# A change to a kernel

A Trainium2 kernel in raw Bass. Each change is traced through the code before it is run; then its result is given, and at the end why.

## The inputs

From the reference program:

~~~python
kernel_name = 'mk_vit_tower_postln_d1_tok_img256_r4_26732d'
~~~

The reference program's inputs, by name, type and shape:

~~~text
x: float32 [2, 64, 128, 64]
L0_tok_W: float32 [64, 1152]
L0_attn_Wq: float32 [64, 64]
L0_attn_bq: float32 [64]
L0_attn_Wk: float32 [64, 64]
L0_attn_bk: float32 [64]
L0_attn_Wv: float32 [64, 64]
L0_attn_bv: float32 [64]
L0_ffn_Wg: float32 [64, 8]
L0_ffn_bg: float32 [8]
L0_ffn_W1: float32 [8, 64, 128]
L0_ffn_b1: float32 [8, 128]
L0_ffn_W2: float32 [8, 128, 64]
L0_ffn_b2: float32 [8, 64]
~~~

## The kernel

This version passes the check below. Parts that the changes do not touch are left out, as marked.

~~~python
from contextlib import ExitStack
import numpy as np
import concourse.bass as bass
from concourse import mybir
F32 = mybir.dt.float32
F32R = mybir.dt.float32r
I32 = mybir.dt.int32
ALU = mybir.AluOpType
ACT = mybir.ActivationFunctionType
AX_X = mybir.AxisListType.X
P = 128
B, C, T, V = 2, 64, 128, 64
PATCH, STRIDE = 16, 8
NPATCH = T // STRIDE
NFREQ = PATCH // 2 + 1
NCOEF = 2 * NFREQ
D = 64
S = V * NPATCH
E, H = 8, 128
OI, O2 = 4, D // 4
TILES = S // P
NT = B * TILES
G = NT // 4
EPS = 1e-5
BIG = float(2.0 ** 60)
RSQRT_MAGIC = float(0x5F3759DF)
NEWTON = 3
PA_ID, PA_II, PA_WQ, PA_WK, PA_WV = 0, 128, 192, 320, 448
PA_BV, PA_BQ, PA_BK = 576, 704, 705
# ... lines 30 to 35 stand in the diff
            return ctx.enter_context(nc.sbuf_tensor(name, shape, dt))
        def sem(name):
            return ctx.enter_context(nc.semaphore(name))
        x_sb = sb("x_sb", [P, B, NPATCH, 4, V])
        tok_sb = sb("tok_sb", [OI * NCOEF, O2 * C + 72])
        attn_sb = sb("attn_sb", [P, PA_N])
        ffn_sb = sb("ffn_sb", [P, PB_N])
        tokw = sb("tokw", [P, 4, 2 * D])
        tokw_pad = sb("tokw_pad", [P, D])
        emb2 = sb("emb2", [P, B, TILES, V, 2])
        q_st = sb("q_st", [P, B, S], F32R)
        k_hi = sb("k_hi", [P, B, S], F32R)
        k_lo = sb("k_lo", [P, B, S], F32R)
        ve = sb("ve", [P, NT, 2 * D])
        prob = sb("prob", [P, 2, S])
        prob_t = sb("prob_t", [P, 2, TILES, 512])
        neg_max = sb("neg_max", [P, NT])
# ... lines 53 to 74 stand in the diff
        wg_hi = sb("wg_hi", [P, E], F32R)
        wg_lo = sb("wg_lo", [P, E], F32R)
        w1_hi = sb("w1_hi", [P, E, H], F32R)
        w1_lo = sb("w1_lo", [P, E, H], F32R)
# ... lines 79 to 88 stand in the diff
        ld_ffn = sem("ld_ffn")
        st_out = sem("st_out")
        wbuild = sem("wbuild")
        tokw_ready = sem("tokw_ready")
        tok_done = sem("tok_done")
# ... lines 94 to 121 stand in the diff
        consts = sem("consts")
        pre_done = sem("pre_done")
        hid_ready = sem("hid_ready")
        down_done = sem("down_done")
        ffn_ready = sem("ffn_ready")
        y_done = sem("y_done")
        fin_ready = sem("fin_ready")
        dchain = sem("dchain")
        pchain = sem("pchain")
        tok_w = tok_sb[:, 0:O2 * C].rearrange("p (o c) -> p o c", c=C)
        dft = tok_sb[:, O2 * C:O2 * C + 72].rearrange("p (q n) -> p q n", q=2)
        ident = attn_sb[:, PA_ID:PA_ID + P]
        twin = attn_sb[:, PA_II:PA_II + D]
        wq2 = attn_sb[:, PA_WQ:PA_WQ + P]
        wk2 = attn_sb[:, PA_WK:PA_WK + P]
        wv_i = attn_sb[:, PA_WV:PA_WV + P]
        bv_0 = attn_sb[:, PA_BV:PA_BV + P]
        bq = attn_sb[:, PA_BQ:PA_BQ + 1]
        bk = attn_sb[:, PA_BK:PA_BK + 1]
        wg2 = attn_sb[:, PA_WG:PA_WG + E]
        bg = attn_sb[:, PA_BG:PA_BG + E]
        before = attn_sb[:, PA_LT:PA_LT + E * E]
        w1_raw = ffn_sb[:, PB_W1:PB_W1 + E * H].rearrange("p (e h) -> p e h", e=E)
        w1b_raw = ffn_sb[:, PB_W1B:PB_W1B + E * H].rearrange("p (e h) -> p e h", e=E)
        w2 = ffn_sb[:, PB_W2:PB_W2 + E * D].rearrange("p (e d) -> p e d", e=E)
        b2_raw = ffn_sb[:, PB_B2:PB_B2 + D]
        wq_s = sb("wq_s", [P, P])
        bq_s = sb("bq_s", [P, 1])
        block = ctx.enter_context(nc.Block())
        @block.sync
        def _(sp):
            sp.dma_start(tok_sb[:, :], tok_pack).then_inc(ld_tok, 16)
            xv = x.rearrange("b c (m q r) v -> b q c m (r v)", q=2, r=4)
            for k in range(4):
                b, m = k // 2, 8 * (k % 2)
                for q in range(2):
                    sp.dma_start(x_sb[q * C:(q + 1) * C, b, m:m + 8, :, :].rearrange("c m r v -> c m (r v)"),
                                 xv[b, q, :, m:m + 8, :]).then_inc(ld_x[k], 16)
                if k == 1:
                    sp.dma_start(attn_sb[:, :], attn_pack).then_inc(ld_attn, 16)
            sp.dma_start(ffn_sb[:, :], ffn_pack).then_inc(ld_ffn, 16)
            ov = out.rearrange("b (p j) d -> b p j d", j=TILES)
            for g in range(G):
                sp.wait_ge(fin_ready, g + 1)
                sp.dma_start(ov[g // 2, :, 4 * (g % 2):4 * (g % 2) + 4, :], fin[:, g, :, :]).then_inc(st_out, 16)
            sp.wait_ge(st_out, 16 * G)
        @block.tensor
        def _(pe):
            pe.wait_ge(ld_tok, 16)
            for hb in range(2):
                for i in range(8):
                    for q in range(2):
                        last = nc.tensor.matmul(bank[hb][q * C:(q + 1) * C, 36 * i:36 * i + 36],
# ... lines 175 to 203 stand in the diff
                    ks = slice(512 * half, 512 * half + 512)
                    dst = quad[:, 2 * (t % 2) + half, :]
                    nc.tensor.matmul(dst, q_st[:, b, P * j:P * j + P], k_hi[:, b, ks], start=True, stop=False)
                    last = nc.tensor.matmul(dst, q_st[:, b, P * j:P * j + P], k_lo[:, b, ks], start=False, stop=True)
                last.then_inc(scores, 1)
# ... lines 209 to 227 stand in the diff
                    kb = 2 * i + half
# ... lines 229 to 282 stand in the diff
                    pe.wait_ge(xm_ready, g + 1)
                if u >= 2:
                    pe.wait_ge(hid_ready, u - 1)
                for half in range(2):
                    e = 2 * i + half
                    dst = quad[:, 2 * (u % 2) + half, :]
                    nc.tensor.matmul(dst, w1_hi[:, e, :], xs[:, g, :], start=True, stop=False)
                    last = nc.tensor.matmul(dst, w1_lo[:, e, :], xm[:, g, :], start=False, stop=True)
                last.then_inc(pre_done, 1)
            def down(u):
                g, i = u // 4, u % 4
# ... lines 294 to 327 stand in the diff
            wv = bank[1][:, 0:288].rearrange("p (o i n) -> p i n o", i=OI, n=9)
            for half in range(2):
                dst = tokw[:, :, D * half:D * half + D].rearrange("p r (i o) -> p i r o", i=OI)[:, :, :, 8:16]
                nc.scalar.copy(dst, wv[:, :, 4 * half:4 * half + 4, :]).then_inc(tokw_ready, 1)
            nc.scalar.copy(tokw_pad[:, :].rearrange("p (i o) -> p i o", i=OI)[:, :, 8:16], wv[:, :, 8, :])\
                .then_inc(tokw_ready, 1)
# ... lines 334 to 364 stand in the diff
                    act.wait_ge(ctx_tok, g - 1)
                nc.scalar.copy(ctx_t[:, g % 2, :], PV).then_inc(ctx_ready, 1)
# ... lines 367 to 372 stand in the diff
                    act.wait_ge(down_done, u - 1)
                nc.scalar.activation(hid[:, u % 2, :, :], quad[:, 2 * (u % 2):2 * (u % 2) + 2, :],
                                     ACT.Gelu).then_inc(hid_ready, 1)
            def ffn_copy(g):
# ... lines 377 to 407 stand in the diff
            chain = [0]
            def link(ins):
                chain[0] += 1
                ins.then_inc(dchain, 1)
                dve.wait_ge(dchain, chain[0])
            dve.wait_ge(wbuild, 1)
            wv = bank[0][:, 0:288].rearrange("p (o i n) -> p i n o", i=OI, n=9)
            for half in range(2):
                dst = tokw[:, :, D * half:D * half + D].rearrange("p r (i o) -> p i r o", i=OI)[:, :, :, 0:8]
                last = nc.vector.tensor_copy(dst, wv[:, :, 4 * half:4 * half + 4, :])
            last = nc.vector.tensor_copy(tokw_pad[:, :].rearrange("p (i o) -> p i o", i=OI)[:, :, 0:8], wv[:, :, 8, :])
            last.then_inc(tokw_ready, 1)
# ... lines 420 to 542 stand in the diff
            def link(ins):
                chain[0] += 1
                ins.then_inc(pchain, 1)
                pool.wait_ge(pchain, chain[0])
# ... lines 547 to 556 stand in the diff
            link(nc.gpsimd.tensor_copy(w1_hi[:, :, :], w1_raw))
            link(nc.gpsimd.tensor_tensor(b2_r[96:P, :], b2_raw[96:P, :], b2_r[96:P, :].bitcast(F32), ALU.subtract))
            link(nc.gpsimd.tensor_tensor(w1_lo[96:P, :, :], w1b_raw[96:P, :, :], w1_lo[96:P, :, :].bitcast(F32), ALU.subtract))
            nc.gpsimd.tensor_tensor(w1_lo[0:D, :, :], w1b_raw[0:D, :, :], w1_hi[0:D, :, :].bitcast(F32), ALU.subtract)\
# ... lines 561 to 602 stand in the diff
    coef = np.concatenate([np.cos(angle), -np.sin(angle)], 0) / np.sqrt(PATCH)
    cols = np.zeros((OI, NCOEF, 2, OI, 9))
    for i in range(OI):
        for q in range(2):
            for h in range(2):
                cols[i, :, q, i, 4 * h:4 * h + 4] = coef[:, 8 * h + 4 * q:8 * h + 4 * q + 4]
        cols[i, :, 1, i, 8] = coef[:, 8:16].sum(1)
    return cols.reshape(OI * NCOEF, 2 * OI * 9).astype(np.float32)
def kernel(**inputs):
    import concourse.bacc as bacc
    from concourse.bass_utils import run_bass_kernel_spmd
    a = {n.removeprefix("L0_"): np.ascontiguousarray(v) for n, v in inputs.items()}
    f4 = np.float32
    w = a["tok_W"].reshape(OI, O2, NCOEF, C).transpose(0, 2, 1, 3).reshape(OI * NCOEF, O2 * C)
    tok_pack = np.concatenate([w, dft_columns()], 1)
    eye = np.eye(D, dtype=f4)
    before = np.tile(np.tril(np.ones((E, E), f4), -1).reshape(1, E * E), (P, 1))
# ... lines 620 to 624 left out
    for at, m in ((PA_WQ, a["attn_Wq"]), (PA_WK, a["attn_Wk"])):
        attn_pack[:, at:at + P] = np.concatenate([two(m), two(m)], 1)
# ... lines 627 to 630 left out
    attn_pack[:, PA_WG:PA_WG + E] = two(a["ffn_Wg"])
    attn_pack[:, PA_BG:PA_BG + E] = rows(a["ffn_bg"])
    attn_pack[:, PA_LT:PA_LT + E * E] = before
    ffn_pack = np.zeros((P, PB_N), f4)
    w1 = a["ffn_W1"].transpose(1, 0, 2).reshape(D, E * H)
    ffn_pack[:, PB_W1:PB_W1 + E * H] = two(w1)
    ffn_pack[0:D, PB_W1B:PB_W1B + E * H] = w1
    off = np.zeros((E, E, H), f4)
    off[np.arange(E), np.arange(E), :] = -BIG
    for low in (0, R_LOW):
        ffn_pack[R_OFF + low:R_OFF + low + E, PB_W1B:PB_W1B + E * H] = off.reshape(E, E * H)
        ffn_pack[R_ONE + low, PB_W1B:PB_W1B + E * H] = a["ffn_b1"].reshape(-1)
        ffn_pack[R_SEL + low:R_SEL + low + E, PB_B2:PB_B2 + D] = a["ffn_b2"]
    ffn_pack[:, PB_W2:PB_W2 + E * D] = a["ffn_W2"].transpose(1, 0, 2).reshape(H, E * D)
# ... lines 645 to 651 left out
~~~

## The check

Each version is built for the chip and then run in the instruction-level simulator with its race detector on. The run must end, and the outputs must be finite and agree with the reference within bounds. A version can fail by a data race, a semaphore race, a deadlock, NaN or inf, wrong values, a read of memory that it has not written, or a refusal by the build. The simulator fills memory that was never written with NaN and refuses most reads of bytes that still belong to an earlier tile.

## Change 1, to the kernel above

~~~diff
--- before.py
+++ after.py
@@ -30,6 +30,11 @@
 PA_WG, PA_BG, PA_LT, PA_N = 706, 714, 722, 786
 PB_W1, PB_W1B, PB_W2, PB_B2, PB_N = 0, 1024, 2048, 2560, 2624
 R_OFF, R_ONE, R_SEL, R_LOW = 64, 72, 73, 32
+TOK_BANK = (2, 3, 0, 1)
+PAD_BANK = (7, 6)
+STEPS = 2 * NT
+POST_PE = ((8, 0), (10, 1), (11, 2), (13, 3))
+FFN_OUT = NT + 5
 def vit_layer(nc, x, tok_pack, attn_pack, ffn_pack, out):
     with ExitStack() as ctx:
         def sb(name, shape, dt=F32):
@@ -53,22 +58,19 @@
         row_sum = sb("row_sum", [P, NT])
         row_inv = sb("row_inv", [P, NT])
         ctx_t = sb("ctx_t", [P, 2, 512])
-        res1 = sb("res1", [P, 2, 4, D])
+        res1 = sb("res1", [P, 4, D])
         h1 = sb("h1", [P, NT, D])
-        res2 = sb("res2", [P, 2, 4, D])
+        res2 = sb("res2", [P, 4, D])
         fin = sb("fin", [P, G, 4, D])
-        bst = sb("bst", [P, 2, 4, 6])
-        mv = sb("mv", [P, 2, 4, 2])
-        nw = sb("nw", [P, 2, 4, 4])
-        bst2 = sb("bst2", [P, 4, 6])
-        mv2 = sb("mv2", [P, 4, 2])
-        nw2 = sb("nw2", [P, 4, 4])
+        bst = sb("bst", [P, 4, 6])
+        mv = sb("mv", [P, 4, 2])
+        nw = sb("nw", [P, 4, 4])
         hl = sb("hl", [P, 2, 4, P])
         hm = sb("hm", [P, 2, 4, P])
-        gate = sb("gate", [P, 2, 4, E])
-        cmp_a = sb("cmp_a", [P, 4, E, E])
-        cmp_b = sb("cmp_b", [P, 4, E, E])
-        cmp_c = sb("cmp_c", [P, 4, E, E])
+        gate = sb("gate", [P, 4, E])
+        ahead = sb("ahead", [P, 4, E, E])
+        tied = sb("tied", [P, 4, E * E])
+        beaten = sb("beaten", [P, 4, E * E])
         rank = sb("rank", [P, 4, E])
         xs = sb("xs", [P, G, 512], F32R)
         xm = sb("xm", [P, G, 512], F32R)
@@ -79,10 +81,13 @@
         b2_r = sb("b2_r", [P, D], F32R)
         hid = sb("hid", [P, 2, 2, 512])
         ffn_t = sb("ffn_t", [P, 2, 512])
-        bank = [ctx.enter_context(nc.psum_tensor(f"bank{i}", [P, 512], F32)) for i in range(4, 8)]
-        quad = ctx.enter_context(nc.psum_tensor("quad", [P, 4, 512], F32))
-        bank = [quad[:, i, :] for i in range(4)] + [t[:, :] for t in bank]
-        PT_A, PT_B, PV, MISC = bank[4], bank[5], bank[6], bank[7]
+        ps = ctx.enter_context(nc.psum_tensor("ps", [P, 8, 512], F32))
+        bank = [ps[:, i, :] for i in range(8)]
+        quad = ps[:, 0:4, :]
+        turned = ps[:, 4:6, :]
+        proj_banks = ((4, 5, 2, 3, 7, 4), (5, 6, 7, 4, 5, 6))
+        PV, MISC = bank[6], bank[7]
+        DOWN = (bank[4], bank[5])
         ld_tok = sem("ld_tok")
         ld_x = [sem(f"ld_x{i}") for i in range(4)]
         ld_attn = sem("ld_attn")
@@ -94,28 +99,29 @@
         pad_done = sem("pad_done")
         emb_a = sem("emb_a")
         emb_b = sem("emb_b")
-        proj = sem("proj")
+        proj_qk = sem("proj_qk")
+        proj_v = sem("proj_v")
+        scaled = sem("scaled")
+        res2_ready = sem("res2_ready")
         qk_act = sem("qk_act")
         qk_dve = sem("qk_dve")
         ve_ready = sem("ve_ready")
         scores = sem("scores")
         maxed = sem("maxed")
         expd = sem("expd")
-        pt_a = sem("pt_a")
-        pt_b = sem("pt_b")
-        ptc_a = sem("ptc_a")
-        ptc_b = sem("ptc_b")
+        pt_done = sem("pt_done")
+        pt_ready = sem("pt_ready")
         pv_done = sem("pv_done")
         ctx_ready = sem("ctx_ready")
         ctx_tok = sem("ctx_tok")
         res1_ready = sem("res1_ready")
-        mv1 = sem("mv1")
+        h_high = sem("h_high")
+        h1_ready = sem("h1_ready")
         h_split = sem("h_split")
         hl_t = sem("hl_t")
         xs_ready = sem("xs_ready")
         gates = sem("gates")
-        gates_sb = sem("gates_sb")
-        hm_ready = sem("hm_ready")
+        mask_ready = sem("mask_ready")
         hm_t = sem("hm_t")
         xm_ready = sem("xm_ready")
         ffnw = sem("ffnw")
@@ -175,29 +181,30 @@
                                                 tok_w[:, 8 * hb + i, :], dft[:, q, :], start=True, stop=True)
                 last.then_inc(wbuild, 1)
             pe.wait_ge(tokw_ready, 4)
-            def tokens(k, dst):
-                b, m = k // 2, 8 * (k % 2)
+            def tokens(k):
+                b, m, dst = k // 2, 8 * (k % 2), bank[TOK_BANK[k]]
                 pe.wait_ge(ld_x[k], 32)
                 for r in range(4):
                     last = nc.tensor.matmul(dst, tokw[:, r, :], x_sb[:, b, m:m + 8, r, :], start=(r == 0), stop=(r == 3))
                 last.then_inc(tok_done, 1)
                 if k % 2:
-                    nc.tensor.matmul(MISC[C:P, 0:V], tokw_pad[:, :], x_sb[:, b, NPATCH - 1, 3, :],
+                    nc.tensor.matmul(bank[PAD_BANK[b]][C:P, 0:V], tokw_pad[:, :], x_sb[:, b, NPATCH - 1, 3, :],
                                      start=True, stop=True).then_inc(pad_done, 1)
-            def project(b, order):
+            def project_qk(b):
                 pe.wait_ge(emb_a, 2 * (b + 1))
                 pe.wait_ge(emb_b, 2 * (b + 1))
                 e2 = emb2[:, b, :, :, :].rearrange("p j v n -> p (j v n)")
                 for half in range(2):
-                    for w, dst in ((wq_s, order[2 * half]), (wk2, order[2 * half + 1])):
-                        nc.tensor.matmul(dst, w[:, :], e2[:, 512 * half:512 * half + 512],
-                                         start=True, stop=True).then_inc(proj, 1)
-                for half in range(2):
-                    for i in range(4):
-                        j = 4 * half + i
-                        last = nc.tensor.matmul(order[4 + half][:, P * i:P * i + P], e2[:, P * j:P * j + P], wv_i,
-                                                start=True, stop=True)
-                    last.then_inc(proj, 1)
+                    for i, w in enumerate((wq_s, wk2)):
+                        nc.tensor.matmul(bank[proj_banks[b][2 * half + i]], w[:, :], e2[:, 512 * half:512 * half + 512],
+                                         start=True, stop=True).then_inc(proj_qk, 1)
+            def project_v(b, half):
+                e2 = emb2[:, b, :, :, :].rearrange("p j v n -> p (j v n)")
+                for i in range(4):
+                    j = 4 * half + i
+                    last = nc.tensor.matmul(bank[proj_banks[b][4 + half]][:, P * i:P * i + P], e2[:, P * j:P * j + P], wv_i,
+                                            start=True, stop=True)
+                last.then_inc(proj_v, 1)
             def score(t):
                 b, j = t // TILES, t % TILES
                 for half in range(2):
@@ -209,19 +216,14 @@
             def turn(t):
                 pe.wait_ge(expd, t + 1)
                 if t >= 1:
-                    pe.wait_ge(ptc_a, t)
-                for kb in range(4):
-                    last = nc.tensor.transpose(PT_A[:, P * kb:P * kb + P], prob[:, t % 2, P * kb:P * kb + P], ident)
-                last.then_inc(pt_a, 1)
-                if t >= 1:
-                    pe.wait_ge(ptc_b, t)
-                for kb in range(4):
-                    last = nc.tensor.transpose(PT_B[:, P * kb:P * kb + P], prob[:, t % 2, 512 + P * kb:512 + P * kb + P], ident)
-                last.then_inc(pt_b, 1)
+                    pe.wait_ge(pt_ready, t)
+                for kb in range(TILES):
+                    last = nc.tensor.transpose(turned[:, kb // 4, P * (kb % 4):P * (kb % 4) + P],
+                                               prob[:, t % 2, P * kb:P * kb + P], ident)
+                last.then_inc(pt_done, 1)
             def weigh(g, i):
                 if i == 0:
-                    pe.wait_ge(ptc_a, 4 * g + 4)
-                    pe.wait_ge(ptc_b, 4 * g + 4)
+                    pe.wait_ge(pt_ready, 4 * g + 4)
                     if g >= 1:
                         pe.wait_ge(ctx_ready, g)
                 for half in range(2):
@@ -229,54 +231,38 @@
                     last = nc.tensor.matmul(PV[half * D:(half + 1) * D, :], ve[:, (g // 2) * TILES + kb, 0:D],
                                             prob_t[:, g % 2, kb, :], start=(i == 0), stop=(i == 3))
                 last.then_inc(pv_done, 1)
-            def post(g, stage):
-                if stage == 0:
-                    pe.wait_ge(ctx_ready, g + 1)
-                    if g >= 1:
-                        pe.wait_ge(xm_ready, g)
-                    for i in range(4):
-                        last = nc.tensor.matmul(MISC[:, D * i:D * i + D], ctx_t[:, g % 2, P * i:P * i + P], twin,
-                                                start=True, stop=True)
-                    last.then_inc(ctx_tok, 1)
-                if stage == 1:
-                    pe.wait_ge(h_split, g + 1)
-                    for i in range(4):
-                        last = nc.tensor.transpose(MISC[:, P * i:P * i + P], hl[:, g % 2, i, :], ident)
-                    last.then_inc(hl_t, 1)
-                if stage == 2:
-                    pe.wait_ge(xs_ready, g + 1)
-                    for i in range(4):
-                        dst = MISC[:, E * i:E * i + E]
-                        nc.tensor.matmul(dst, xs[:, g, P * i:P * i + P], wg_hi[:, :], start=True, stop=False)
-                        last = nc.tensor.matmul(dst, xs[:, g, P * i:P * i + P], wg_lo[:, :], start=False, stop=True)
-                    last.then_inc(gates, 1)
-                if stage == 3:
-                    pe.wait_ge(hm_ready, g + 1)
-                    for i in range(4):
-                        last = nc.tensor.transpose(MISC[:, P * i:P * i + P], hm[:, g % 2, i, :], ident)
-                    last.then_inc(hm_t, 1)
-            tokens(0, bank[2])
-            tokens(1, bank[3])
-            pe.wait_ge(emb_a, 1)
-            pe.wait_ge(emb_b, 1)
-            tokens(2, bank[2])
-            project(0, (bank[0], bank[1], bank[4], bank[5], bank[6], bank[3]))
-            pe.wait_ge(ve_ready, 2)
-            tokens(3, bank[3])
-            pe.wait_ge(qk_dve, 4)
-            score(0)
-            project(1, (bank[4], bank[5], bank[6], bank[2], bank[3], bank[7]))
-            pe.wait_ge(qk_dve, 8)
-            pe.wait_ge(ve_ready, 4)
-            score(1)
-            for t in range(NT):
-                turn(t)
-                if t + 2 < NT:
-                    score(t + 2)
-                if t >= 4:
-                    weigh((t - 4) // 4, t % 4)
-                if t >= 8:
-                    post((t - 8) // 4, t % 4)
+            def ctx_to_tokens(g):
+                pe.wait_ge(ctx_ready, g + 1)
+                if g >= 1:
+                    pe.wait_ge(mask_ready, g)
+                for i in range(4):
+                    last = nc.tensor.matmul(MISC[:, D * i:D * i + D], ctx_t[:, g % 2, P * i:P * i + P], twin,
+                                            start=True, stop=True)
+                last.then_inc(ctx_tok, 1)
+            def turn_x(g):
+                pe.wait_ge(h_split, g + 1)
+                if g >= 1:
+                    pe.wait_ge(xm_ready, g)
+                for i in range(4):
+                    last = nc.tensor.transpose(MISC[:, P * i:P * i + P], hl[:, g % 2, i, :], ident)
+                last.then_inc(hl_t, 1)
+            def gate_scores(g):
+                pe.wait_ge(xs_ready, g + 1)
+                if g == 0:
+                    pe.wait_ge(consts, 1)
+                for i in range(4):
+                    dst = MISC[:, E * i:E * i + E]
+                    nc.tensor.matmul(dst, xs[:, g, P * i:P * i + P], wg_hi[:, :], start=True, stop=False)
+                    last = nc.tensor.matmul(dst, xs[:, g, P * i:P * i + P], wg_lo[:, :], start=False, stop=True)
+                last.then_inc(gates, 1)
+            def turn_flags(g):
+                pe.wait_ge(mask_ready, g + 1)
+                pe.wait_ge(h_high, g + 1)
+                if g + 1 < G:
+                    pe.wait_ge(res1_ready, g + 2)
+                for i in range(4):
+                    last = nc.tensor.transpose(MISC[:, P * i:P * i + P], hm[:, g % 2, i, :], ident)
+                last.then_inc(hm_t, 1)
             def up(u):
                 g, i = u // 4, u % 4
                 if i == 0:
@@ -294,34 +280,65 @@
                 pe.wait_ge(hid_ready, u + 1)
                 if i == 0 and g >= 2:
                     pe.wait_ge(ffn_ready, g - 1)
-                dst = (PT_A, PT_B)[g % 2]
+                dst = DOWN[g % 2]
                 for half in range(2):
                     last = nc.tensor.matmul(dst[half * D:(half + 1) * D, :], w2[:, 2 * i + half, :], hid[:, u % 2, half, :],
                                             start=(i == 0), stop=(i == 3))
                 last.then_inc(down_done, 1)
-            def to_tokens(g):
+            def ffn_to_tokens(g):
                 pe.wait_ge(ffn_ready, g + 1)
                 if g >= 1:
-                    pe.wait_ge(fin_ready, g)
+                    pe.wait_ge(res2_ready, g)
                 for i in range(4):
                     dst = PV[:, D * i:D * i + D]
                     nc.tensor.matmul(dst, ffn_t[:, g % 2, P * i:P * i + P], twin, start=True, stop=False)
                     last = nc.tensor.matmul(dst, xm[:, g, P * i:P * i + P], b2_r[:, :], start=False, stop=True)
                 last.then_inc(y_done, 1)
-            pe.wait_ge(ffnw, 1)
-            pe.wait_ge(expd, NT)
-            up(0)
-            for u in range(NT):
-                if u + 1 < NT:
-                    up(u + 1)
-                if u < 4:
-                    weigh(3, u)
-                if u < 8:
-                    post(2 + u // 4, u % 4)
-                down(u)
-                if u >= 5 and u % 4 == 1:
-                    to_tokens(u // 4 - 1)
-            to_tokens(G - 1)
+            tokens(0)
+            tokens(1)
+            tokens(2)
+            project_qk(0)
+            project_v(0, 0)
+            tokens(3)
+            pe.wait_ge(qk_dve, 1)
+            project_v(0, 1)
+            pe.wait_ge(qk_dve, 4)
+            pe.wait_ge(emb_a, 4)
+            pe.wait_ge(emb_b, 4)
+            score(0)
+            score(1)
+            pe.wait_ge(ve_ready, 2)
+            project_qk(1)
+            pe.wait_ge(qk_dve, 6)
+            project_v(1, 0)
+            project_v(1, 1)
+            for step in range(STEPS):
+                if step < NT:
+                    if step == 0:
+                        pe.wait_ge(qk_dve, 8)
+                        pe.wait_ge(ve_ready, 4)
+                    turn(step)
+                    if step + 2 < NT:
+                        score(step + 2)
+                else:
+                    u = step - NT
+                    if u == 0:
+                        pe.wait_ge(ffnw, 1)
+                        up(0)
+                    if u + 1 < NT:
+                        up(u + 1)
+                for g in range(G):
+                    if 4 * g + 4 <= step < 4 * g + 8:
+                        weigh(g, step % 4)
+                    for at, stage in POST_PE:
+                        if step == 4 * g + at:
+                            (ctx_to_tokens, turn_x, gate_scores, turn_flags)[stage](g)
+                if step >= NT:
+                    down(step - NT)
+                for g in range(G - 1):
+                    if step == FFN_OUT + 4 * g:
+                        ffn_to_tokens(g)
+            ffn_to_tokens(G - 1)
         @block.scalar
         def _(act):
             act.wait_ge(wbuild, 2)
@@ -334,31 +351,30 @@
             def emb(k):
                 b, c = k // 2, k % 2
                 act.wait_ge(tok_done, k + 1)
-                src = (bank[2], bank[3])[c][0:C, :].rearrange("p (j v) -> p j v", v=V)
+                src = bank[TOK_BANK[k]][0:C, :].rearrange("p (j v) -> p j v", v=V)
                 ins = nc.scalar.copy(emb2[0:C, b, :, :, c], src)
                 if c:
                     act.wait_ge(pad_done, b + 1)
-                    ins = nc.scalar.copy(emb2[C:P, b, TILES - 1, :, 1], MISC[C:P, 0:V])
+                    ins = nc.scalar.copy(emb2[C:P, b, TILES - 1, :, 1], bank[PAD_BANK[b]][C:P, 0:V])
                 ins.then_inc(emb_a, 1)
-            def high_parts(b, order):
-                for half in range(2):
-                    for w, (dst, bias) in enumerate(((q_st, bq_s), (k_hi, bk))):
-                        act.wait_ge(proj, 6 * b + 2 * half + w + 1)
-                        nc.scalar.activation(dst[:, b, 512 * half:512 * half + 512], order[2 * half + w],
-                                             ACT.Identity, bias=bias[:, 0:1]).then_inc(qk_act, 1)
+            def high_parts(b, half, w):
+                dst, bias = ((q_st, bq_s), (k_hi, bk))[w]
+                act.wait_ge(proj_qk, 4 * b + 2 * half + w + 1)
+                nc.scalar.activation(dst[:, b, 512 * half:512 * half + 512], bank[proj_banks[b][2 * half + w]],
+                                     ACT.Identity, bias=bias[:, 0:1]).then_inc(qk_act, 1)
             def softmax(t):
                 act.wait_ge(maxed, t + 1)
                 if t >= 2:
-                    act.wait_ge(pt_b, t - 1)
+                    act.wait_ge(pt_done, t - 1)
                 nc.scalar.activation(prob[:, t % 2, :], quad[:, 2 * (t % 2):2 * (t % 2) + 2, :].rearrange("p a n -> p (a n)"),
                                      ACT.Exp, bias=neg_max[:, t:t + 1], accum_out=row_sum[:, t:t + 1]).then_inc(expd, 1)
             def copy_turned(t):
                 g = t // 4
                 if g >= 2 and t % 4 == 0:
                     act.wait_ge(pv_done, 4 * (g - 1))
-                act.wait_ge(pt_a, t + 1)
-                nc.scalar.copy(prob_t[:, g % 2, 0:4, P * (t % 4):P * (t % 4) + P],
-                               PT_A.rearrange("p (k n) -> p k n", n=P)).then_inc(ptc_a, 1)
+                act.wait_ge(pt_done, t + 1)
+                nc.scalar.copy(prob_t[:, g % 2, :, P * (t % 4):P * (t % 4) + P],
+                               turned.rearrange("p a (k n) -> p (a k) n", n=P)).then_inc(pt_ready, 1)
             def ctx_copy(g):
                 act.wait_ge(pv_done, 4 * g + 4)
                 if g >= 2:
@@ -367,6 +383,9 @@
             def xs_copy(g):
                 act.wait_ge(hl_t, g + 1)
                 nc.scalar.copy(xs[:, g, :], MISC).then_inc(xs_ready, 1)
+            def xm_copy(g):
+                act.wait_ge(hm_t, g + 1)
+                nc.scalar.copy(xm[:, g, :], MISC).then_inc(xm_ready, 1)
             def gelu(u):
                 act.wait_ge(pre_done, u + 1)
                 if u >= 2:
@@ -377,31 +396,34 @@
                 act.wait_ge(down_done, 4 * g + 4)
                 if g >= 2:
                     act.wait_ge(y_done, g - 1)
-                nc.scalar.copy(ffn_t[:, g % 2, :], (PT_A, PT_B)[g % 2]).then_inc(ffn_ready, 1)
+                nc.scalar.copy(ffn_t[:, g % 2, :], DOWN[g % 2]).then_inc(ffn_ready, 1)
             emb(0)
             emb(1)
-            act.wait_ge(ld_attn, 16)
             emb(2)
-            high_parts(0, (bank[0], bank[1], bank[4], bank[5]))
+            act.wait_ge(scaled, 1)
+            for n in range(4):
+                high_parts(0, n // 2, n % 2)
             emb(3)
             softmax(0)
-            high_parts(1, (bank[4], bank[5], bank[6], bank[2]))
-            for t in range(NT):
-                if t + 1 < NT:
-                    softmax(t + 1)
-                copy_turned(t)
-                if t >= 7 and t % 4 == 3:
-                    ctx_copy(t // 4 - 1)
-                if t >= 9 and t % 4 == 1:
-                    xs_copy((t - 8) // 4)
-            for u in range(NT):
-                gelu(u)
-                if u == 3:
-                    ctx_copy(3)
-                if u in (1, 5):
-                    xs_copy(2 + u // 4)
-                if u >= 4 and u % 4 == 0:
-                    ffn_copy(u // 4 - 1)
+            high_parts(1, 0, 0)
+            high_parts(1, 0, 1)
+            high_parts(1, 1, 0)
+            high_parts(1, 1, 1)
+            for step in range(STEPS):
+                if step < NT:
+                    if step + 1 < NT:
+                        softmax(step + 1)
+                    copy_turned(step)
+                else:
+                    gelu(step - NT)
+                for g in range(G):
+                    if step == 4 * g + 7:
+                        ctx_copy(g)
+                    for at, stage in POST_PE:
+                        if step == 4 * g + at and stage in (1, 3):
+                            (xs_copy if stage == 1 else xm_copy)(g)
+                    if step == FFN_OUT + 4 * g - 1:
+                        ffn_copy(g)
             ffn_copy(G - 1)
         @block.vector
         def _(dve):
@@ -420,123 +442,130 @@
             def emb(k):
                 b, c = k // 2, k % 2
                 dve.wait_ge(tok_done, k + 1)
-                src = (bank[2], bank[3])[c][C:P, :].rearrange("p (j v) -> p j v", v=V)
+                src = bank[TOK_BANK[k]][C:P, :].rearrange("p (j v) -> p j v", v=V)
                 if c:
                     nc.vector.tensor_copy(emb2[C:P, b, TILES - 1, :, 0], src[:, 0, :])
                 nc.vector.tensor_copy(emb2[C:P, b, 0:TILES - 1, :, c], src[:, 1:TILES, :]).then_inc(emb_b, 1)
-            def low_parts(b, order):
-                for half in range(2):
-                    sl = slice(512 * half, 512 * half + 512)
-                    dve.wait_ge(qk_act, 4 * b + 2 * half + 1)
-                    nc.vector.scalar_tensor_tensor(q_st[D:P, b, sl], order[2 * half][D:P, :], bq_s[D:P, 0:1],
-                                                   q_st[D:P, b, sl].bitcast(F32), op0=ALU.add, op1=ALU.subtract)\
-                        .then_inc(qk_dve, 1)
-                    dve.wait_ge(qk_act, 4 * b + 2 * half + 2)
-                    nc.vector.scalar_tensor_tensor(k_lo[:, b, sl], order[2 * half + 1], bk,
-                                                   k_hi[:, b, sl].bitcast(F32), op0=ALU.add, op1=ALU.subtract)\
-                        .then_inc(qk_dve, 1)
-            def v_emb(b, order):
-                for half in range(2):
-                    dve.wait_ge(proj, 6 * b + 5 + half)
-                    t0 = TILES * b + 4 * half
-                    nc.vector.tensor_tensor(ve[:, t0:t0 + 4, :], order[4 + half].rearrange("p (i n) -> p i n", i=4),
-                                            bv_0.unsqueeze(1).to_broadcast([P, 4, P]), ALU.add).then_inc(ve_ready, 1)
+            def low_parts(b, half):
+                sl = slice(512 * half, 512 * half + 512)
+                dve.wait_ge(qk_act, 4 * b + 2 * half + 1)
+                nc.vector.scalar_tensor_tensor(q_st[D:P, b, sl], bank[proj_banks[b][2 * half]][D:P, :], bq_s[D:P, 0:1],
+                                               q_st[D:P, b, sl].bitcast(F32), op0=ALU.add, op1=ALU.subtract)\
+                    .then_inc(qk_dve, 1)
+                dve.wait_ge(qk_act, 4 * b + 2 * half + 2)
+                nc.vector.scalar_tensor_tensor(k_lo[:, b, sl], bank[proj_banks[b][2 * half + 1]], bk,
+                                               k_hi[:, b, sl].bitcast(F32), op0=ALU.add, op1=ALU.subtract)\
+                    .then_inc(qk_dve, 1)
+            def v_emb(b, half):
+                dve.wait_ge(proj_v, 2 * b + half + 1)
+                t0 = TILES * b + 4 * half
+                nc.vector.tensor_tensor(ve[:, t0:t0 + 4, :], bank[proj_banks[b][4 + half]].rearrange("p (i n) -> p i n", i=4),
+                                        bv_0.unsqueeze(1).to_broadcast([P, 4, P]), ALU.add).then_inc(ve_ready, 1)
             def rowmax(t):
                 dve.wait_ge(scores, t + 1)
                 nc.vector.tensor_reduce(neg_max[:, t:t + 1],
                                         quad[:, 2 * (t % 2):2 * (t % 2) + 2, :].rearrange("p a n -> p (a n)"),
                                         axis=AX_X, op=ALU.max, negate=True).then_inc(maxed, 1)
-            def copy_turned(t):
-                g = t // 4
-                if g >= 2 and t % 4 == 0:
-                    dve.wait_ge(pv_done, 4 * (g - 1))
-                dve.wait_ge(pt_b, t + 1)
-                nc.vector.tensor_copy(prob_t[:, g % 2, 4:8, P * (t % 4):P * (t % 4) + P],
-                                      PT_B.rearrange("p (k n) -> p k n", n=P)).then_inc(ptc_b, 1)
-            def residual1(g):
-                link(nc.vector.reciprocal(row_inv[:, 4 * g:4 * g + 4], row_sum[:, 4 * g:4 * g + 4]))
-                dve.wait_ge(ctx_tok, g + 1)
-                if g >= 2:
-                    dve.wait_ge(h_split, g - 1)
-                for i in range(4):
-                    t = 4 * g + i
-                    last = nc.vector.scalar_tensor_tensor(res1[:, g % 2, i, :], MISC[:, D * i:D * i + D], row_inv[:, t:t + 1],
-                                                          ve[:, t, D:2 * D], op0=ALU.mult, op1=ALU.add)
-                last.then_inc(res1_ready, 1)
-                dve.wait_ge(res1_ready, g + 1)
-                for i in range(4):
-                    last = nc.vector.bn_stats(bst[:, g % 2, i, :], res1[:, g % 2, i, :])
+            def statistics(stats, pairs, sums):
+                for i in range(4):
+                    last = nc.vector.bn_stats(stats[:, i, :], sums[:, i, :])
                 link(last)
                 for i in range(4):
-                    last = nc.vector.bn_aggr(mv[:, g % 2, i, :], bst[:, g % 2, i, :])
-                last.then_inc(mv1, 1)
-            def gate_bias(g):
-                dve.wait_ge(gates, g + 1)
-                if g >= 2:
-                    dve.wait_ge(hm_ready, g - 1)
-                nc.vector.tensor_tensor(gate[:, g % 2, :, :], MISC[:, 0:4 * E].rearrange("p (i e) -> p i e", e=E),
-                                        bg.unsqueeze(1).to_broadcast([P, 4, E]), ALU.add).then_inc(gates_sb, 1)
-            def xm_copy(g):
-                dve.wait_ge(hm_t, g + 1)
-                nc.vector.tensor_copy(xm[:, g, :], MISC).then_inc(xm_ready, 1)
-            def norm2(g):
-                dve.wait_ge(y_done, g + 1)
-                link(nc.vector.tensor_tensor(res2[:, g % 2, :, :], PV[:, 0:4 * D].rearrange("p (i d) -> p i d", d=D),
-                                             h1[:, 4 * g:4 * g + 4, :], ALU.add))
-                for i in range(4):
-                    last = nc.vector.bn_stats(bst2[:, i, :], res2[:, g % 2, i, :])
+                    last = nc.vector.bn_aggr(pairs[:, i, :], stats[:, i, :])
                 link(last)
-                for i in range(4):
-                    last = nc.vector.bn_aggr(mv2[:, i, :], bst2[:, i, :])
-                link(last)
-                a, y, z = nw2[:, :, 0], nw2[:, :, 1], nw2[:, :, 2]
-                link(nc.vector.tensor_scalar(a, mv2[:, :, 1], EPS, None, ALU.add))
+            def inverse_root(work, pairs):
+                a, y, z = work[:, :, 0], work[:, :, 1], work[:, :, 2]
+                link(nc.vector.tensor_scalar(a, pairs[:, :, 1], EPS, None, ALU.add))
                 link(nc.vector.tensor_scalar(y.bitcast(I32), a.bitcast(I32), -0.5, RSQRT_MAGIC, ALU.mult, ALU.add))
                 for _ in range(NEWTON):
                     link(nc.vector.scalar_tensor_tensor(z, y, -0.5, y, op0=ALU.mult, op1=ALU.mult))
                     link(nc.vector.tensor_tensor(z, z, a, ALU.mult))
                     link(nc.vector.scalar_tensor_tensor(y, z, 1.5, y, op0=ALU.add, op1=ALU.mult))
-                for i in range(4):
-                    last = nc.vector.tensor_scalar(fin[:, g, i, :], res2[:, g % 2, i, :], mv2[:, i, 0:1], nw2[:, i, 1:2],
+            def residual1(g):
+                link(nc.vector.reciprocal(row_inv[:, 4 * g:4 * g + 4], row_sum[:, 4 * g:4 * g + 4]))
+                dve.wait_ge(ctx_tok, g + 1)
+                for i in range(4):
+                    t = 4 * g + i
+                    last = nc.vector.scalar_tensor_tensor(res1[:, i, :], MISC[:, D * i:D * i + D], row_inv[:, t:t + 1],
+                                                          ve[:, t, D:2 * D], op0=ALU.mult, op1=ALU.add)
+                last.then_inc(res1_ready, 1)
+                dve.wait_ge(res1_ready, g + 1)
+                statistics(bst, mv, res1)
+            def norm1(g):
+                inverse_root(nw, mv)
+                for i in range(4):
+                    last = nc.vector.tensor_scalar(h1[:, 4 * g + i, :], res1[:, i, :], mv[:, i, 0:1], nw[:, i, 1:2],
+                                                   ALU.subtract, ALU.mult)
+                last.then_inc(h1_ready, 1)
+                dve.wait_ge(h1_ready, g + 1)
+                s, hv = g % 2, h1[:, 4 * g:4 * g + 4, :]
+                link(nc.vector.tensor_copy(hl[:, s, :, 0:D].bitcast(F32R), hv))
+                nc.vector.tensor_tensor(hl[:, s, :, D:P], hv, hl[:, s, :, 0:D], ALU.subtract).then_inc(h_split, 1)
+            def choose(g):
+                s = g % 2
+                dve.wait_ge(gates, g + 1)
+                if g == 0:
+                    dve.wait_ge(consts, 1)
+                if g >= 2:
+                    dve.wait_ge(hm_t, g - 1)
+                link(nc.vector.tensor_tensor(gate[:, :, :], MISC[:, 0:4 * E].rearrange("p (i e) -> p i e", e=E),
+                                             bg.unsqueeze(1).to_broadcast([P, 4, E]), ALU.add))
+                link(nc.vector.tensor_tensor(ahead[:, :, :, :], gate[:, :, :].unsqueeze(2).to_broadcast([P, 4, E, E]),
+                                             gate[:, :, :].unsqueeze(3).to_broadcast([P, 4, E, E]), ALU.subtract))
+                flat = ahead[:, :, :, :].rearrange("p i e j -> p i (e j)")
+                link(nc.vector.scalar_tensor_tensor(tied[:, :, :], flat, 0.0, before.unsqueeze(1).to_broadcast([P, 4, E * E]),
+                                                    op0=ALU.is_equal, op1=ALU.mult))
+                link(nc.vector.scalar_tensor_tensor(beaten[:, :, :], flat, 0.0, tied[:, :, :], op0=ALU.is_gt, op1=ALU.add))
+                link(nc.vector.tensor_reduce(rank[:, :, :], beaten[:, :, :].rearrange("p i (e j) -> p i e j", e=E),
+                                             axis=AX_X, op=ALU.add))
+                for low in (0, R_LOW):
+                    nc.vector.tensor_scalar(hm[:, s, :, R_SEL + low:R_SEL + low + E], rank[:, :, :], 1.5, None, ALU.is_lt)
+                nc.vector.tensor_scalar(hm[:, s, :, R_OFF:R_OFF + E], rank[:, :, :], 1.5, None, ALU.is_gt).then_inc(mask_ready, 1)
+            def norm2(g):
+                dve.wait_ge(y_done, g + 1)
+                if g >= 1:
+                    dve.wait_ge(fin_ready, g)
+                nc.vector.tensor_tensor(res2[:, :, :], PV[:, 0:4 * D].rearrange("p (i d) -> p i d", d=D),
+                                        h1[:, 4 * g:4 * g + 4, :], ALU.add).then_inc(res2_ready, 1)
+                dve.wait_ge(res2_ready, g + 1)
+                statistics(bst, mv, res2)
+                inverse_root(nw, mv)
+                for i in range(4):
+                    last = nc.vector.tensor_scalar(fin[:, g, i, :], res2[:, i, :], mv[:, i, 0:1], nw[:, i, 1:2],
                                                    ALU.subtract, ALU.mult)
                 last.then_inc(fin_ready, 1)
             dve.wait_ge(ld_attn, 16)
             nc.vector.tensor_scalar(wq_s[:, :], wq2, D ** -0.5, None, ALU.mult)
-            link(nc.vector.tensor_scalar(bq_s[:, :], bq, D ** -0.5, None, ALU.mult))
+            nc.vector.tensor_scalar(bq_s[:, :], bq, D ** -0.5, None, ALU.mult).then_inc(scaled, 1)
+            dve.wait_ge(scaled, 1)
             emb(0)
             emb(1)
             emb(2)
-            low_parts(0, (bank[0], bank[1], bank[4], bank[5]))
-            v_emb(0, (bank[0], bank[1], bank[4], bank[5], bank[6], bank[3]))
+            low_parts(0, 0)
+            low_parts(0, 1)
+            v_emb(0, 0)
             emb(3)
             rowmax(0)
-            low_parts(1, (bank[4], bank[5], bank[6], bank[2]))
-            v_emb(1, (bank[4], bank[5], bank[6], bank[2], bank[3], bank[7]))
+            v_emb(0, 1)
             rowmax(1)
-            for t in range(NT):
-                copy_turned(t)
-                if t + 2 < NT:
-                    rowmax(t + 2)
-                if t >= 8:
-                    g = (t - 8) // 4
-                    if t % 4 == 0:
+            low_parts(1, 0)
+            low_parts(1, 1)
+            v_emb(1, 0)
+            v_emb(1, 1)
+            for step in range(STEPS):
+                if step + 2 < NT:
+                    rowmax(step + 2)
+                for g in range(G):
+                    if step == 4 * g + 8:
                         residual1(g)
-                    if t % 4 == 2:
-                        gate_bias(g)
-                    if t % 4 == 3:
-                        xm_copy(g)
-            for u in range(8):
-                g = 2 + u // 4
-                if u % 4 == 0:
-                    residual1(g)
-                if u % 4 == 2:
-                    gate_bias(g)
-                if u % 4 == 3:
-                    xm_copy(g)
-                if u == 6:
-                    norm2(0)
-            for g in range(1, G):
-                norm2(g)
+                    if step == 4 * g + 9:
+                        norm1(g)
+                    if step == 4 * g + 11:
+                        choose(g)
+                for g in range(G - 1):
+                    if step == FFN_OUT + 4 * g:
+                        norm2(g)
+            norm2(G - 1)
         @block.gpsimd
         def _(pool):
             chain = [0]
@@ -547,10 +576,11 @@
             link(nc.gpsimd.memset(hm[:, :, :, D:P], 0.0))
             hm_lo = hm[:, :, :, D:P].rearrange("p a i (z n) -> p a i z n", n=R_LOW)
             for a in range(2):
-                nc.gpsimd.memset(hm_lo[:, a, :, :, R_ONE - D], 1.0)
+                link(nc.gpsimd.memset(hm_lo[:, a, :, :, R_ONE - D], 1.0))
             pool.wait_ge(ld_attn, 16)
             link(nc.gpsimd.tensor_copy(wg_hi[:, :], wg2))
-            link(nc.gpsimd.tensor_tensor(wg_lo[:, :], wg2, wg_hi[:, :].bitcast(F32), ALU.subtract))
+            nc.gpsimd.tensor_tensor(wg_lo[:, :], wg2, wg_hi[:, :].bitcast(F32), ALU.subtract).then_inc(consts, 1)
+            pool.wait_ge(consts, 1)
             pool.wait_ge(ld_ffn, 16)
             link(nc.gpsimd.tensor_copy(b2_r[:, :], b2_raw))
             link(nc.gpsimd.tensor_copy(w1_lo[D:P, :, :], w1b_raw[D:P, :, :]))
@@ -561,42 +591,10 @@
                 .then_inc(ffnw, 1)
             pool.wait_ge(ffnw, 1)
             for g in range(G):
-                s = g % 2
-                pool.wait_ge(mv1, g + 1)
-                a, y, z = nw[:, s, :, 0], nw[:, s, :, 1], nw[:, s, :, 2]
-                link(nc.gpsimd.tensor_scalar(a, mv[:, s, :, 1], EPS, None, ALU.add))
-                link(nc.gpsimd.tensor_scalar(y.bitcast(I32), a.bitcast(I32), -0.5, RSQRT_MAGIC, ALU.mult, ALU.add))
-                link(nc.gpsimd.tensor_scalar(a, a, -0.5, None, ALU.mult))
-                for _ in range(NEWTON):
-                    link(nc.gpsimd.tensor_tensor(z, y, y, ALU.mult))
-                    link(nc.gpsimd.tensor_tensor(z, z, a, ALU.mult))
-                    link(nc.gpsimd.tensor_scalar(z, z, 1.5, None, ALU.add))
-                    link(nc.gpsimd.tensor_tensor(y, z, y, ALU.mult))
-                for i in range(4):
-                    last = nc.gpsimd.tensor_scalar(h1[:, 4 * g + i, :], res1[:, s, i, :], mv[:, s, i, 0:1], nw[:, s, i, 1:2],
-                                                   ALU.subtract, ALU.mult)
-                link(last)
+                pool.wait_ge(h1_ready, g + 1)
                 if g >= 2:
                     pool.wait_ge(hm_t, g - 1)
-                hv = h1[:, 4 * g:4 * g + 4, :]
-                nc.gpsimd.tensor_copy(hm[:, s, :, 0:D].bitcast(F32R), hv)
-                link(nc.gpsimd.tensor_copy(hl[:, s, :, 0:D].bitcast(F32R), hv))
-                nc.gpsimd.tensor_tensor(hl[:, s, :, D:P], hv, hl[:, s, :, 0:D], ALU.subtract).then_inc(h_split, 1)
-                pool.wait_ge(gates_sb, g + 1)
-                sj = gate[:, s, :, :].unsqueeze(2).to_broadcast([P, 4, E, E])
-                se = gate[:, s, :, :].unsqueeze(3).to_broadcast([P, 4, E, E])
-                lt = before.rearrange("p (e j) -> p e j", e=E).unsqueeze(1).to_broadcast([P, 4, E, E])
-                link(nc.gpsimd.tensor_tensor(cmp_c[:, :, :, :], sj, se, ALU.subtract))
-                nc.gpsimd.tensor_scalar(cmp_a[:, :, :, :], cmp_c[:, :, :, :], 0.0, None, ALU.is_gt)
-                link(nc.gpsimd.tensor_scalar(cmp_b[:, :, :, :], cmp_c[:, :, :, :], 0.0, None, ALU.is_equal))
-                link(nc.gpsimd.tensor_tensor(cmp_c[:, :, :, :], cmp_b[:, :, :, :], lt, ALU.mult))
-                link(nc.gpsimd.tensor_tensor(cmp_b[:, :, :, :], cmp_a[:, :, :, :], cmp_c[:, :, :, :], ALU.add))
-                link(nc.gpsimd.tensor_tensor(cmp_a[:, :, :, 0:4], cmp_b[:, :, :, 0:4], cmp_b[:, :, :, 4:8], ALU.add))
-                link(nc.gpsimd.tensor_tensor(cmp_c[:, :, :, 0:2], cmp_a[:, :, :, 0:2], cmp_a[:, :, :, 2:4], ALU.add))
-                link(nc.gpsimd.tensor_tensor(rank[:, :, :], cmp_c[:, :, :, 0], cmp_c[:, :, :, 1], ALU.add))
-                nc.gpsimd.tensor_scalar(hm[:, s, :, R_SEL:R_SEL + E], rank[:, :, :], 1.5, None, ALU.is_lt)
-                nc.gpsimd.tensor_scalar(hm[:, s, :, R_LOW + R_SEL:R_LOW + R_SEL + E], rank[:, :, :], 1.5, None, ALU.is_lt)
-                nc.gpsimd.tensor_scalar(hm[:, s, :, R_OFF:R_OFF + E], rank[:, :, :], 1.5, None, ALU.is_gt).then_inc(hm_ready, 1)
+                nc.gpsimd.tensor_copy(hm[:, g % 2, :, 0:D].bitcast(F32R), h1[:, 4 * g:4 * g + 4, :]).then_inc(h_high, 1)
 def dft_columns():
     k, p = np.arange(NFREQ)[:, None], np.arange(PATCH)[None, :]
     angle = 2 * np.pi * k * p / PATCH
~~~

### Trace

1. The diff, hunk by hunk.
   - Constants: TOK_BANK, PAD_BANK, STEPS=32, POST_PE, FFN_OUT=21.
   - SBUF: `res1`, `res2`, `bst`, `mv`, `nw`, `gate` lose their double slot; `cmp_*` become `ahead`, `tied`, `beaten`.
   - PSUM: one tensor `ps` of 8 banks. `quad` is 0-3, `turned` 4-5, PV 6, MISC 7, DOWN 4/5.
   - Semaphores: `proj` splits into `proj_qk` and `proj_v`, and `pt_*`/`ptc_*` merge into `pt_done`/`pt_ready`. New: `scaled`, `res2_ready`, `h_high`, `h1_ready`, `mask_ready`.
   - PE: prologue reordered, loop of 32 steps, `pe.wait_ge(expd, NT)` gone.
   - ACT: copies all of `turned`, takes `xm_copy`, drops its `ld_attn` wait.
   - DVE: takes norm1 and the top-2 choice.
   - Pool: memsets of ones linked, `consts` incremented, loop reduced to one copy.

2. Prologue banks on PE. `tokens(0..2)` write banks 2, 3, 0, and the pad for b=0 goes to bank 7. Banks 0 and 1 held the weight build, read before `tokw_ready` reaches 4 (3 from ACT, 1 from DVE). `project_qk(0)` writes 4, 5, 2, 3 after `emb_a`>=2 and `emb_b`>=2, so the readers of 2 and 3 are done. `project_v(0,0)` writes bank 7, whose pad is read before `emb_a`=2. `tokens(3)` writes bank 1 and pad bank 6, both free. `project_v(0,1)` writes bank 4 after `qk_dve`>=1; DVE had waited `qk_act`>=1, so both readers are done. Closed.

3. Scores and batch 1. `score(0)` writes banks 0 and 1 after `emb_a`, `emb_b`>=4. `score(1)` writes banks 2 and 3, read by the half-1 parts and covered by `qk_dve`>=4. `project_qk(1)` writes 5, 6, 7, 4: 5 is free by `qk_dve`>=2, 6 by `emb_a`>=4, 7 and 4 by `ve_ready`>=2. `project_v(1,*)` writes 5 and 6 after `qk_dve`>=6. `turn(0)` writes 4 and 5 after `qk_dve`>=8 and `ve_ready`>=4. No overlap.

4. Can the prologue lock? DVE runs `v_emb(0,0)`, `emb(3)`, `rowmax(0)`, `v_emb(0,1)`, `rowmax(1)`. PE issues `project_v(0,1)`, `score(0)` and `score(1)` before its wait `ve_ready`>=2, so `rowmax(0)` and `v_emb(0,1)` are served. ACT waits in `softmax(0)` for `maxed`>=1, which needs `emb_a`=4, given by the preceding `emb(3)`. Then `high_parts(1,…)` waits for `proj_qk` 5..8, issued after `ve_ready`=2. No cycle.

5. Dropped waits. ACT reads `bk` after `act.wait_ge(scaled, 1)`; DVE increments `scaled` after its own `ld_attn` wait, so the load is ordered. `bq_s` carries the increment and `wq_s` precedes it on DVE, a strict FIFO in the Trainium skill's page on PSUM. PE reads `wq_s` after `emb_b`>=2, which comes after DVE waited `scaled`. Removing `expd`>=NT: `up(0)` is at step 16, and `turn(15)` had waited `expd`>=16. Closed.

6. Turned probabilities. `turn(t)` waits `expd` t+1 and `pt_ready` t, and writes banks 4 and 5. The single ACT copy views [P,2,512] as [P,8,128], stride 512 = 4*128, so the grouping holds. `softmax(t)` overwrites prob slot t%2 after `pt_done`>=t-1. `prob_t` slot 0 is rewritten at t=8 after `pv_done`>=4, and slot 1 at t=12 after 8. `weigh(3,0)` at step 16 waits `pt_ready`>=16 ahead of `down(0)` into bank 4. Good.

7. MISC, first group and overlap. Steps: `ctx_to_tokens(0)` 8, `turn_x(0)` 10, `gate_scores(0)` 11, `ctx_to_tokens(1)` 12, `turn_flags(0)` 13, `turn_x(1)` 14, `gate_scores(1)` 15.
   - Step 10 waits `h_split`>=1, after `residual1(0)` read MISC.
   - Step 11 waits `xs_ready`>=1.
   - Step 12 waits `mask_ready`>=1, after `choose(0)` read the gates.
   - Step 13 waits `res1_ready`>=2, so `residual1(1)` has read bank 7.
   - Step 14 waits `xm_ready`>=1.
   - Last: `turn_flags(3)` at 25 has no next group and waits `mask_ready`>=4.
   Every writer follows the last reader.

8. Does step 13 deadlock? `res1_ready`=2 comes from DVE step 12, which needs `ctx_tok`=2 from PE step 12, `ctx_ready`=2 from ACT step 11 and `pv_done`=8 from PE step 11. DVE's `rowmax(14)` at step 12 needs `score(14)`, issued in PE step 12 before the post stage. ACT's `xm_copy(0)` sits in its step 13 after `softmax(14)`, which needs DVE step 12. All references point backwards.

9. Tail. `up(4)` in step 19 needs `xm_ready` 2 (step 17), `up(8)` in 23 needs 3 (21), `up(12)` in 27 needs 4 (25). `ffn_copy(0)` is ACT step 20 with `down_done`>=4 from step 19; then 24, 28, and the final one after the loop. `ffn_to_tokens(0)` at 21 writes PV; `ctx_copy(3)` read PV at ACT step 19, before `ffn_ready`=1. Later ones wait `res2_ready`>=g, incremented by the add that reads PV. `down(8)` reuses bank 4 after `ffn_ready`>=1. Closed.

10. Single-slot DVE buffers. `residual1(1)` rewrites `res1`, `bst`, `mv` after `dve.wait_ge(h1_ready, 1)` in `norm1(0)`. At step 21 both `norm1(3)` and `norm2(0)` run; the first `for g` loop puts `norm1(3)` first, and `h1_ready`>=4 is waited before `norm2(0)` reuses `mv` and `nw`. Later `norm2` waits `fin_ready`>=g. `rank` is read by three unlinked operations, but `choose(1)` waits `gates`>=2, which follows PE's `mask_ready`>=1 wait.

11. Does `reciprocal` read `row_sum` too early? In `residual1(g)` it precedes the `ctx_tok` wait. For g=0, `rowmax(10)` at step 8 waited `scores`>=11, after PE saw `expd`>=9. For g=2 at step 16, `scores`>=16 implies `expd`>=14, and tiles 8..11 are needed. For g=3, tiles 12..15 need `expd`=16; no rowmax gives that. However `residual1(2)` waited `ctx_tok`>=3, incremented at PE step 16 after `turn(15)` waited `expd`>=16. Ordered.

12. `hl` has no wait of its own in `norm1(2)`. Its slot 0 was read by `turn_x(0)` at PE step 10; DVE has waited `ctx_tok`>=3 from PE step 16, and the Trainium skill's TensorE page says matmuls complete in program order. The same holds for slot 1 with `ctx_tok`>=4. Ordered.

13. `hm` has two writers. Pool writes columns 0:64, waiting `h1_ready` g+1 and, for g>=2, `hm_t`>=g-1. DVE writes 64:72, 73:81, 105:113, after `consts`>=1 for the memsets and with the same `hm_t` wait. Columns 72 and 104 are the ones. PE waits `mask_ready` and `h_high`, and saw `consts` in `gate_scores(0)`. All columns are written and ordered.

14. Values and legality. `ahead` = gate_j - gate_e. `tied` is (==0)*before with `before` 1 for j<e, `beaten` adds (>0), and the sum over j gives the old rank. Newton is (y*-0.5*y*a+1.5)*y, the old form. Shapes are [P,4,8,8] and [P,4,64]. Every DVE operation has at most one PSUM tensor, Pool touches none, and the new DVE operations start at partition 0. `xm` by ACT has the form of `xs_copy`.

15. Each semaphore has one incrementing engine, or a full count is awaited (`tokw_ready`=4). No fault was found. The riskiest new access is `turn_flags(g)` overwriting MISC between `ctx_to_tokens(g+1)` and `turn_x(g+1)`; `pe.wait_ge(res1_ready, g + 2)` and `pe.wait_ge(xm_ready, g)` close it. The forecast is a pass.

Verdict before the run: it passes the check (chance of passing: 90 in 100).

### Result

The version passed the check.

## Why change 1 passed

A near version failed with a data race:

~~~text
RaceCondition: Single-core race (core 0)
READ(wg_hi) without proper synchronization with prior op WRITE(wg_hi) which is Pool instruction #8, but this READ is only synchronized with Pool instructions through #4.
Prior Instruction I-1395 :  PL TensorCopy wait:S[ld_attn]>=16 out=[dt.float32r@wg_hi_set:[[8, 128], [1, 8]]] in=[dt.float32@attn_sb_set+706:[[786, 128], [1, 8]]]  update:S[pchain]++1
Current Instruction I-369 :  PE Matmult wait:S[xs_ready]>=1 out=[dt.float32@ps_set+3584:[[4096, 128], [1, 8]]] in=[dt.float32r@wg_hi_set:[[8, 128], [1, 8]], dt.float32r@xs_set:[[2048, 128], [1, 128]]] start_tensor_calc=True stop_tensor_calc=False tile_size=(128, 128) tile_position=(0, 0) 
~~~

From that version to this one:

~~~diff
--- before.py
+++ after.py
@@ -249,4 +249,6 @@
             def gate_scores(g):
                 pe.wait_ge(xs_ready, g + 1)
+                if g == 0:
+                    pe.wait_ge(consts, 1)
                 for i in range(4):
                     dst = MISC[:, E * i:E * i + E]
@@ -334,5 +336,5 @@
                 if step >= NT:
                     down(step - NT)
-                for g in range(G):
+                for g in range(G - 1):
                     if step == FFN_OUT + 4 * g:
                         ffn_to_tokens(g)
@@ -503,4 +505,6 @@
                 s = g % 2
                 dve.wait_ge(gates, g + 1)
+                if g == 0:
+                    dve.wait_ge(consts, 1)
                 if g >= 2:
                     dve.wait_ge(hm_t, g - 1)
@@ -520,4 +524,6 @@
             def norm2(g):
                 dve.wait_ge(y_done, g + 1)
+                if g >= 1:
+                    dve.wait_ge(fin_ready, g)
                 nc.vector.tensor_tensor(res2[:, :, :], PV[:, 0:4 * D].rearrange("p (i d) -> p i d", d=D),
                                         h1[:, 4 * g:4 * g + 4, :], ALU.add).then_inc(res2_ready, 1)
@@ -557,4 +563,5 @@
                     if step == 4 * g + 11:
                         choose(g)
+                for g in range(G - 1):
                     if step == FFN_OUT + 4 * g:
                         norm2(g)
@@ -570,8 +577,9 @@
             hm_lo = hm[:, :, :, D:P].rearrange("p a i (z n) -> p a i z n", n=R_LOW)
             for a in range(2):
-                nc.gpsimd.memset(hm_lo[:, a, :, :, R_ONE - D], 1.0)
+                link(nc.gpsimd.memset(hm_lo[:, a, :, :, R_ONE - D], 1.0))
             pool.wait_ge(ld_attn, 16)
             link(nc.gpsimd.tensor_copy(wg_hi[:, :], wg2))
-            link(nc.gpsimd.tensor_tensor(wg_lo[:, :], wg2, wg_hi[:, :].bitcast(F32), ALU.subtract))
+            nc.gpsimd.tensor_tensor(wg_lo[:, :], wg2, wg_hi[:, :].bitcast(F32), ALU.subtract).then_inc(consts, 1)
+            pool.wait_ge(consts, 1)
             pool.wait_ge(ld_ffn, 16)
             link(nc.gpsimd.tensor_copy(b2_r[:, :], b2_raw))
~~~

The easiest place to break is the gate product. In the old kernel Pool incremented `h_split` after its setup work, so PE reached `wg_hi` through `h_split`, `hl_t` and `xs_ready`. Change 1 moves that split to DVE, so this chain no longer carries Pool's writes of `wg_hi` and `wg_lo`.

The near version shows the gap. PE I-369 waits only `S[xs_ready]>=1`, reads `wg_hi` and writes `ps_set+3584`, which is 7*512, bank 7 (MISC). Pool I-1395, the copy into `wg_hi`, is Pool instruction #8, and PE is ordered only through #4. That copy increments only `pchain`, on which Pool alone waits.

This version puts `.then_inc(consts, 1)` on the `wg_lo` subtract, which comes after Pool waited for the `wg_hi` copy. `pe.wait_ge(consts, 1)` in `gate_scores(0)` then covers both tensors. The message supplies the rule: a read needs a synchronization path from the write. The memsets come before the `wg_lo` subtract on Pool, which puts `hm` behind the same increment. Later groups need no repeat, as the constants are never rewritten.

The other large risk, sharing MISC between two groups, is closed by `pe.wait_ge(res1_ready, g + 2)`, `pe.wait_ge(xm_ready, g)`, `pe.wait_ge(xs_ready, g + 1)` and `pe.wait_ge(mask_ready, g)`.

On a chip. No chip run of this version is shown, and a pass in the simulator leaves that open.

The trace in hindsight. The forecast was right. Steps 7 and 8 carried it, with the MISC sharing and its order of steps, and steps 10 to 13 closed the buffers that lost a slot or a wait. There is a gap: step 13 uses `consts` only for the `hm` memsets, and no step asks who writes `wg_hi` and `wg_lo` before the gate matmul, although moving `h_split` off Pool removed their old protection. Step 15 therefore named MISC as the riskiest access, while the near run failed on `wg_hi`. The pass settles for the simulator the `row_sum` and `hl` orderings of steps 11 and 12, which rest on waits made for other purposes. No step rested on left-out lines.

To carry over. When a semaphore's increment moves from one engine to another, list everything the old engine had written before it, constants included, and find the new wait that orders each of those writes before its reader.
